# A change to a kernel

A Trainium2 kernel in raw Bass. Each change is traced through the code before it is run; then its result is given, and at the end why.

## The inputs

From the reference program:

~~~python
kernel_name = 'mk_decoder_postln_d4_seqx_r8_6d6d22'
~~~

The reference program's inputs, by name, type and shape:

~~~text
x: float32 [4, 512, 128]
ctx_1024: float32 [4, 154, 128]
mask_BxS2_if1: int32 [4, 154]
mask_BxSxS2_ik0: int32 [4, 512, 154]
mask_BxS2_bk0: bool [4, 154]
L0_attn_Wq: float32 [128, 128]
L0_attn_Wk: float32 [128, 128]
L0_attn_Wv: float32 [128, 128]
L0_xattn_w_q: float32 [128, 128]
L0_xattn_w_k: float32 [128, 128]
L0_xattn_w_v: float32 [128, 128]
L0_xattn_w_o: float32 [128, 128]
L0_ffn_gate_weight: float32 [16, 128]
L0_ffn_e_bias: float32 [16]
L0_ffn_gate_proj: float32 [16, 64, 128]
L0_ffn_up_proj: float32 [16, 64, 128]
L0_ffn_down_proj: float32 [16, 128, 64]
L1_attn_q_proj_weight: float32 [128, 128]
L1_attn_k_proj_weight: float32 [128, 128]
L1_attn_v_proj_weight: float32 [128, 128]
L1_attn_o_proj_weight: float32 [128, 128]
L1_xattn_Wq: float32 [128, 128]
L1_xattn_Wkv: float32 [16, 128]
L1_xattn_Wc: float32 [128, 128]
L1_ffn_ln_g: float32 [128]
L1_ffn_ln_b: float32 [128]
L1_ffn_attn_w: float32 [128, 128]
L1_ffn_attn_b: float32 [128]
L1_ffn_gate_w: float32 [128, 8]
L1_ffn_w1: float32 [8, 128, 512]
L1_ffn_b1: float32 [8, 512]
L1_ffn_w2: float32 [8, 512, 128]
L1_ffn_b2: float32 [8, 128]
L1_ffn_next_w: float32 [128, 128]
L1_ffn_next_b: float32 [128]
L2_attn_wq1: float32 [16, 128, 8]
L2_attn_wk1: float32 [16, 128, 8]
L2_attn_wq2: float32 [16, 128, 8]
L2_attn_wk2: float32 [16, 128, 8]
L2_attn_wv: float32 [16, 128, 8]
L2_attn_ln_gamma: float32 [128]
L2_attn_ln_beta: float32 [128]
L2_attn_lamb: float32 []
L2_xattn_W_kv: float32 [128, 256]
L2_xattn_b_kv: float32 [256]
L2_xattn_W_q: float32 [128, 128]
L2_xattn_b_q: float32 [128]
L2_xattn_W_o: float32 [128, 128]
L2_xattn_b_o: float32 [128]
L2_ffn_gate_w: float32 [128, 64]
L2_ffn_shared_gate_w: float32 [128, 1]
L2_ffn_shared_gate_up_w: float32 [128, 512]
L2_ffn_shared_down_w: float32 [256, 128]
L2_ffn_expert_gate_up_w: float32 [64, 128, 128]
L2_ffn_expert_down_w: float32 [64, 64, 128]
L3_attn_Wqkv: float32 [384, 128]
L3_attn_bqkv: float32 [384]
L3_attn_Wproj: float32 [128, 128]
L3_attn_bproj: float32 [128]
L3_attn_scale: float32 []
L3_xattn_ln_x_g: float32 [128]
L3_xattn_ln_x_b: float32 [128]
L3_xattn_ln_l_g: float32 [128]
L3_xattn_ln_l_b: float32 [128]
L3_xattn_q_gamma: float32 [64]
L3_xattn_k_gamma: float32 [64]
L3_xattn_W_q: float32 [128, 128]
L3_xattn_W_kv: float32 [128, 256]
L3_xattn_W_out: float32 [128, 128]
L3_xattn_b_out: float32 [128]
L3_ffn_Wqkv: float32 [6, 128, 3072]
L3_ffn_q_scale: float32 [6, 64]
L3_ffn_k_scale: float32 [6, 64]
L3_ffn_Wo: float32 [6, 1024, 128]
L3_ffn_ln_g: float32 [6, 128]
L3_ffn_ln_b: float32 [6, 128]
L3_ffn_W1: float32 [6, 128, 682]
L3_ffn_b1: float32 [6, 682]
L3_ffn_W2: float32 [6, 341, 128]
L3_ffn_b2: float32 [6, 128]
~~~

## The kernel

This version passes the check below. Parts that the changes do not touch are left out, as marked.

~~~python
from contextlib import ExitStack
import concourse.bass as bass
from concourse import mybir
F32 = mybir.dt.float32
BF16 = mybir.dt.bfloat16
I32 = mybir.dt.int32
U32 = mybir.dt.uint32
ALU = mybir.AluOpType
ACT = mybir.ActivationFunctionType
AX = mybir.AxisListType
P = 128
B, S, D = 4, 512, 128
CTX = 154
T = B * S
QT = S // P
NT = T // P
WINDOW = 32
H, DH = 16, 8
PAIRS = H // 2
EPS = 1e-5
MASKED = -1e20
KT_CTX = ((0, P), (P, CTX - P))
KT_SELF = tuple((P * i, P) for i in range(QT))
STAGES = tuple(range(12))
Q_PIECES = (0, 0, 1, 1, 0, 2)
K_PIECES = (0, 1, 0, 1, 2, 0)
MAX_ROW = DH * len(Q_PIECES)
KEY_BIAS_ROW = MAX_ROW + 3
def ds(start, size):
    return bass.ds(start, size)
_USED = {}
def room(nc, stack):
    def sbuf(name, shape, dtype=F32):
        _USED[name] = n = _USED.get(name, 0) + 1
        return stack.enter_context(nc.sbuf_tensor(f"{name}_{n}", shape, dtype))
    return sbuf
def signals(nc, stack, *names):
    handles = {}
    for name in (*names, "held"):
        _USED[name] = n = _USED.get(name, 0) + 1
        handles[name] = stack.enter_context(nc.semaphore(f"{name}_{n}"))
    return handles
# ... lines 43 to 45 left out
        def _(sp):
            for handle in s.values():
                sp.sem_clear(handle)
def hold(engine, s, sem, value):
    engine.wait_ge(sem, value)
    engine.sem_inc(s["held"], 1)
class Chain:
    def __init__(self, engine, sem, before=0):
        self.engine, self.sem, self.before, self.n = engine, sem, before, 0
# ... lines 55 to 62 left out
    sbuf = room(nc, stack)
# ... lines 64 to 66 left out
    g.ident = sbuf("identity", [P, P])
    g.ident_bf = sbuf("identity_bf", [P, P], BF16)
# ... lines 69 to 72 left out
    g.select_q = sbuf("select_q", [P, 3, PAIRS * P], BF16)
    g.select_k = sbuf("select_k", [P, 3, PAIRS * P], BF16)
    g.ones_pattern = sbuf("ones_pattern", [1, P], BF16)
    g.max_pattern = sbuf("max_pattern", [6, P], BF16)
    g.ones_bf = sbuf("ones_bf", [1, S], BF16)
# ... lines 78 to 81 left out
    g.bank = [stack.enter_context(nc.psum_tensor(f"bank{i}", [P, S], F32)) for i in range(8)]
# ... lines 83 to 88 left out
            def _(sp):
                sp.dma_start(g.x[:, :, :], io["x"].rearrange("b (t p) d -> p (b t) d", p=P)).then_inc(s["loaded"], 16)
                sp.dma_start(g.xT[:, :], io["xT"]).then_inc(s["loaded"], 16)
                sp.dma_start(g.ctxT[:, :], io["ctxT"]).then_inc(s["loaded"], 16)
                sp.dma_start(g.ident[:, :], io["c_ident"]).then_inc(s["loaded"], 16)
                sp.wait_ge(s["loaded"], 64)
# ... lines 95 to 111 left out
            def _(act):
                act.wait_ge(s["filled"], 4)
                nc.scalar.activation(g.warm[:, :], g.zero[:, :], ACT.Exp).then_inc(s["filled"], 1)
        clear(nc, s)
def finish(nc, g, source, y, w_out=None, bias_row=None):
    moved = source != "tokens"
    with ExitStack() as stack:
        sbuf = room(nc, stack)
# ... lines 120 to 130 left out
        with nc.Block() as block:
# ... lines 132 to 181 left out
            def _(act):
                with act.Fori(0, B // 2) as i:
                    for u in range(2):
                        if moved:
                            b = i * 2 + u
                            src = y[:, ds(b * S, S)] if source == "transposed" else y[:, ds(b * QT, QT), :]
                            dst = y_now[:, u, :]
                            if source == "heads":
                                dst = dst.rearrange("p (t d) -> p t d", t=QT)
# ... lines 191 to 201 left out
            def _(dve):
                with dve.Fori(0, B // 2) as i:
# ... lines 204 to 217 left out
                    for u in range(2):
# ... lines 219 to 221 left out
                        for t in range(QT):
                            nc.vector.tensor_scalar(new[:, u, t, :], z[:, u, t, :], moments[:, u, t, 0:1],
                                                    rstd[:, u, t:t + 1], ALU.subtract, ALU.mult).then_inc(s["new_ready"], 1)
# ... lines 225 to 232 left out
    def __init__(self, w, context, parts, bias=None):
        self.w, self.context, self.parts, self.bias = w, context, parts, bias
class Values:
    def __init__(self, w, context, rows, bias_row=None):
        self.w, self.context, self.rows, self.bias_row = w, context, rows, bias_row
def project(nc, g, projections, values):
    with ExitStack() as stack:
        sbuf = room(nc, stack)
        nk = CTX if values.context else S
        whole = g.ctxT if values.context else g.xT
# ... lines 243 to 249 left out
        with nc.Block() as block:
            @block.gpsimd
            def _(pool):
                with pool.Fori(0, B // 2) as i:
                    for u in range(2):
                        b = i * 2 + u
                        hold(pool, s, s["values_ready"], b + 1)
                        nc.gpsimd.tensor_copy(src[u][:, :], whole[:, ds(b * nk, nk)]).then_inc(s["src_copied"], 1)
            @block.tensor
            def _(pe):
                def products(b, v):
# ... lines 261 to 271 left out
                    for t, (first, count) in enumerate(tiles):
                        lhs = src[v][:, first:first + count]
# ... lines 274 to 280 left out
                pe.sem_inc(s["values_ready"], 2)
# ... lines 282 to 288 left out
            def _(act):
                with act.Fori(0, B // 2) as i:
                    for v in range(2):
                        b = i * 2 + v
                        for j, job in enumerate(projections):
                            u, k = j % 2, (CTX if job.context else S)
                            bias = g.zero[:, 0:1] if job.bias is None else job.bias[:, 0:1]
# ... lines 296 to 303 left out
                            nc.scalar.activation(job.parts[:, 1, ds(b * k, k)], rest[:, u, 0:k],
                                                 ACT.Copy).then_inc(s["second_ready"], 1)
            @block.vector
            def _(dve):
                with dve.Fori(0, B // 2) as i:
                    for v in range(2):
                        b = i * 2 + v
                        for j, job in enumerate(projections):
                            u, k = j % 2, (CTX if job.context else S)
                            here = ds(b * k, k)
                            dve.wait_ge(s["full_ready"], b * n + (j + 1))
                            dve.wait_ge(s["first_ready"], b * n + (j + 1))
                            nc.vector.tensor_tensor(rest[:, u, 0:k], full[:, u, 0:k], job.parts[:, 0, here],
                                                    ALU.subtract).then_inc(s["rest_ready"], 1)
                            dve.wait_ge(s["second_ready"], b * n + (j + 1))
                            nc.vector.tensor_tensor(job.parts[:, 2, here], rest[:, u, 0:k], job.parts[:, 1, here],
                                                    ALU.subtract).then_inc(s["third_ready"], 1)
                            dve.wait_ge(s["third_ready"], b * n + (j + 1))
                        dve.wait_ge(s["values_ready"], b + 3)
                        for t, (first, count) in enumerate(tiles):
                            src_v = g.bank[4 * v + 2][0:count, t * P:(t + 1) * P].rearrange("p (h d) -> p h d", h=H)
                            dst = values.rows[0:count, ds((b * len(tiles) + t) * H, H), 0:DH]
                            nc.vector.tensor_copy(dst, src_v).then_inc(s["values_stored"], 1)
        clear(nc, s)
def attend(nc, g, q_parts, k_parts, rows, out, context, causal=False, key_bias=None, mask=None):
# ... lines 329 to 424 stand in the diff
                                       start=False, stop=True, skip_group_check=True)
            if mask:
                ins = nc.tensor.matmul(bank[:, :], g.ident_bf[0:kn, :], mask[k][0:kn, ds(b * S, S)],
                                       start=False, stop=True, skip_group_check=True)
            if key_bias is not None:
# ... lines 430 to 623 stand in the diff
        s = signals(nc, stack, "loaded", "filled")
        with nc.Block() as block:
            @block.sync
            def _(sp):
                for dst, src in copies:
                    sp.dma_start(dst, src).then_inc(s["loaded"], 16)
                sp.wait_ge(s["loaded"], 16 * len(copies))
            @block.vector
            def _(dve):
                for buffers, value in ((ones, 1.0), (zeros, 0.0)):
                    for dst in buffers:
                        nc.vector.memset(dst, value).then_inc(s["filled"], 1)
        clear(nc, s)
def flat_bias(key_bias):
    return key_bias[:, :, :].rearrange("o b k -> o (b k)")
def context_attention_0(nc, g, io):
    with ExitStack() as stack:
        sbuf = room(nc, stack)
        w = {n: sbuf(f"w_{n}", [P, D]) for n in ("q", "k", "v", "o")}
        q_parts = sbuf("q_parts", [P, 3, T], BF16)
        k_parts = sbuf("k_parts", [P, 3, B * CTX], BF16)
        rows = sbuf("value_rows", [P, B * len(KT_CTX) * H, DH + 1])
        out = sbuf("heads_out", [P, NT, D])
# ... lines 647 to 651 left out
        with ExitStack() as inner:
            s = signals(nc, inner, "biased")
            with nc.Block() as block:
                @block.vector
                def _(dve):
                    nc.vector.tensor_scalar(key_bias[:, :, 0:CTX], keep[:, :].rearrange("o (b k) -> o b k", b=B),
                                            0.0, MASKED, ALU.is_equal, ALU.mult).then_inc(s["biased"], 1)
            clear(nc, s)
        project(nc, g, [Projection(w["q"], False, q_parts), Projection(w["k"], True, k_parts)],
                Values(w["v"], True, rows))
        attend(nc, g, q_parts, k_parts, rows, out, context=True, key_bias=flat_bias(key_bias))
        finish(nc, g, "heads", out, w["o"])
def causal_attention_1(nc, g, io):
    with ExitStack() as stack:
        sbuf = room(nc, stack)
        w = {n: sbuf(f"w_{n}", [P, D]) for n in ("q", "k", "v", "o")}
        q_parts = sbuf("q_parts", [P, 3, T], BF16)
        k_parts = sbuf("k_parts", [P, 3, T], BF16)
# ... lines 670 to 672 left out
        project(nc, g, [Projection(w["q"], False, q_parts), Projection(w["k"], False, k_parts)],
                Values(w["v"], False, rows))
        attend(nc, g, q_parts, k_parts, rows, out, context=False, causal=True)
        finish(nc, g, "heads", out, w["o"])
def remembered_attention_1(nc, g, io):
    with ExitStack() as stack:
        sbuf = room(nc, stack)
        w = {n: sbuf(f"w_{n}", [P, D]) for n in ("q", "k", "v", "o")}
        q_parts = sbuf("q_parts", [P, 3, T], BF16)
        k_parts = sbuf("k_parts", [P, 3, B * CTX], BF16)
# ... lines 683 to 699 left out
                def _(dve):
                    for i in range(B * 2):
                        n = KT_CTX[i % 2][1]
                        v = rows[0:n, i * H:(i + 1) * H, :]
                        nc.vector.tensor_scalar(v, v, taken[0:n, i:i + 1], None, ALU.mult).then_inc(s["weighted"], 1)
            clear(nc, s)
        attend(nc, g, q_parts, k_parts, rows, out, context=True, key_bias=flat_bias(key_bias))
        finish(nc, g, "heads", out, w["o"])
def count_best_rows(nc, g, w_q, iota, ones_column, key_bias, taken):
    with ExitStack() as stack:
        sbuf = room(nc, stack)
# ... lines 711 to 713 left out
        at = sbuf("best_at", [P, QT])
# ... lines 715 to 739 left out
            def _(act):
                with act.Fori(0, B) as b:
                    act.wait_ge(s["q_ready"], b + 1)
                    nc.scalar.activation(qT[:, :], g.bank[0][:, :], ACT.Copy).then_inc(s["q_copied"], 1)
# ... lines 744 to 767 left out
        sbuf = room(nc, stack)
# ... lines 769 to 783 left out
        sbuf = room(nc, stack)
# ... lines 785 to 792 left out
            def _(pool):
                with pool.Fori(0, B) as b:
                    hold(pool, s, s["moments_done"], b * QT + QT)
                    nc.gpsimd.tensor_scalar(shifted[:, :], moments[:, :, 1], EPS, None, ALU.add).then_inc(s["shift_done"], 1)
                    hold(pool, s, s["shift_done"], b + 1)
                    nc.gpsimd.tensor_tensor(rstd[:, :], shifted[:, :], g.power[:, 0:QT], ALU.pow).then_inc(s["rstd_done"], 1)
# ... lines 799 to 830 left out
def context_attention_2(nc, g, io):
    with ExitStack() as stack:
        sbuf = room(nc, stack)
        w = {n: sbuf(f"w_{n}", [P, D]) for n in ("q", "k", "v", "o")}
        q_parts = sbuf("q_parts", [P, 3, T], BF16)
        k_parts = sbuf("k_parts", [P, 3, B * CTX], BF16)
# ... lines 837 to 841 left out
        mask = [sbuf(f"mask{i}", [n, T], BF16) for i, (_, n) in enumerate(KT_CTX)]
# ... lines 843 to 851 left out
                def _(dve):
                    for i in range(2):
                        nc.vector.tensor_scalar(mask[i][:, :], keep[i][:, :], 0.0, MASKED, ALU.is_equal,
                                                ALU.mult).then_inc(s["masked"], 1)
# ... lines 856 to 858 left out
        attend(nc, g, q_parts, k_parts, rows, out, context=True, mask=mask)
        finish(nc, g, "heads", out, w["o"], b_o)
def spread_experts(nc, g, combine, n_experts, parts):
    with ExitStack() as stack:
        sbuf = room(nc, stack)
        split = sbuf("split", [P, 3, NT, n_experts], BF16)
        left = sbuf("split_left", [P, NT, n_experts])
# ... lines 866 to 868 left out
            def _(dve):
                chain = Chain(dve, s["split_done"])
                chain.step(nc.vector.tensor_copy(split[:, 0], combine[:, :, :]))
                chain.step(nc.vector.tensor_tensor(left[:, :, :], combine[:, :, :], split[:, 0], ALU.subtract))
                chain.step(nc.vector.tensor_copy(split[:, 1], left[:, :, :]))
                chain.step(nc.vector.tensor_tensor(split[:, 2], left[:, :, :], split[:, 1], ALU.subtract))
# ... lines 875 to 887 left out
            def _(act):
                for n in range(3 * B):
                    j, b = n % 3, n // 3
                    act.wait_ge(s["turned"], n + 1)
                    nc.scalar.activation(parts[0:n_experts, j, b * S:(b + 1) * S], g.bank[n % 4][0:n_experts, :],
                                         ACT.Copy).then_inc(s["stored"], 1)
# ... lines 894 to 899 left out
            def _(pe):
                for t in range(NT):
                    ins = nc.tensor.matmul(g.bank[t // QT][:, (t % QT) * P:(t % QT) * P + n_out],
                                           g.xT[:, t * P:(t + 1) * P], w[:, 0:n_out], start=True, stop=True)
                    if t % QT == QT - 1:
                        ins.then_inc(s["ready"], 1)
            @block.vector
            def _(dve):
                for b in range(B):
                    dve.wait_ge(s["ready"], b + 1)
                    src = g.bank[b][:, :].rearrange("p (t e) -> p t e", t=QT)[:, :, 0:n_out]
                    nc.vector.tensor_copy(logits[:, b * QT:(b + 1) * QT, :], src).then_inc(s["stored"], 1)
# ... lines 912 to 936 left out
        self.count = sbuf("top_count", [P, NT])
def experts(nc, g, weights, n_pairs, n_experts, parts, select, yT):
    half = T // 2
    with ExitStack() as stack:
        sbuf = room(nc, stack)
# ... lines 942 to 945 left out
        nothing = sbuf("nothing", [P, S], BF16)
# ... lines 947 to 1036 left out
def grouped_experts_0(nc, g, io):
    E, G, K = 16, 4, 4
    with ExitStack() as stack:
        sbuf = room(nc, stack)
# ... lines 1041 to 1059 left out
                def _(act):
                    nc.scalar.activation(scores[:, :, :], logits[:, :, :], ACT.Exp, scale=-1.0).then_inc(s["exp_done"], 1)
# ... lines 1062 to 1098 left out
def limited_experts_2(nc, g, io):
    E, K, CAPACITY = 64, 8, 64
    C = E + 1
    n_pairs = E // 2 + 2
    with ExitStack() as stack:
        sbuf = room(nc, stack)
# ... lines 1105 to 1126 left out
                def _(act):
                    nc.scalar.activation(combine[:, :, E], logits[:, :, E], ACT.Exp, scale=-1.0).then_inc(s["exp_done"], 1)
                    act.wait_ge(s["shifted"], 2)
                    nc.scalar.activation(probs[:, :, :], logits[:, :, 0:E], ACT.Exp).then_inc(s["exp_done"], 1)
# ... lines 1131 to 1177 left out
def fixed_experts_1(nc, g, io):
    E, F = 8, 4
    PACK = 2 * F * P + F + 1
    with ExitStack() as stack:
        sbuf = room(nc, stack)
# ... lines 1183 to 1253 left out
                def _(act):
                    with act.Fori(0, B // 2) as i:
                        for u in range(2):
                            act.wait_ge(s["turned"], i * 2 + u + 1)
                            nc.scalar.activation(znT[:, u, :], g.bank[u][:, :], ACT.Identity, bias=columns[:, 1:2],
                                                 scale=columns[:, 0:1]).then_inc(s["scaled"], 1)
# ... lines 1260 to 1338 left out
        sbuf = room(nc, stack)
# ... lines 1340 to 1371 left out
                act.sem_inc(s["out_done"], 1)
# ... lines 1373 to 1413 left out
        sbuf = room(nc, stack)
# ... lines 1415 to 1433 left out
                def _(pe):
                    pe.wait_ge(s["summed"], 2)
                    nc.tensor.matmul(g.bank[0][:, 0:1], all_ones[:, :], absolute[:, :], start=True,
                                     stop=True).then_inc(s["total"], 1)
# ... lines 1438 to 1444 left out
        block = size // 2
# ... lines 1446 to 1450 left out
    part = view[:, :, first:first + count]
# ... lines 1452 to 1458 left out
        sbuf = room(nc, stack)
# ... lines 1460 to 1467 left out
        minus_max, threshold, count = (sbuf(f"srt_{n}", [P, QT]) for n in ("minus_max", "threshold", "count"))
# ... lines 1469 to 1476 left out
            def _(pool):
                with pool.Fori(0, B // 2) as i:
                    for u in range(2):
                        nc.gpsimd.tensor_copy(src[u][:, :], g.xT[:, ds((i * 2 + u) * S, S)]).then_inc(s["src_copied"], 1)
                    hold(pool, s, s["v_ready"], i * 2 + 2)
# ... lines 1482 to 1605 left out
                        nc.vector.tensor_scalar(minus_max[:, :], first, -1.0, None, ALU.mult).then_inc(s["max_done"], 1)
# ... lines 1607 to 1636 left out
def latent_attention_3(nc, g, io):
    HEADS, WIDE = 2, 64
    TILES = QT + 2
    SELF, ALL = S, S + CTX
    with ExitStack() as stack:
        sbuf = room(nc, stack)
# ... lines 1643 to 1648 left out
        context = sbuf("context", [P, B, 2, D])
# ... lines 1650 to 1660 left out
        maxima, minus_max = sbuf("lat_maxima", [P, 2, 2]), sbuf("lat_minus_max", [P, 2])
        probs = [sbuf(f"lat_probs{u}", [P, ALL]) for u in range(2)]
# ... lines 1663 to 1750 left out
                act.sem_inc(s["exp_done"], 4)
# ... lines 1752 to 1782 left out
                dve.sem_inc(s["out_done"], 2)
# ... lines 1784 to 1819 left out
                        nc.vector.tensor_reduce(maxima[:, u, 0:1], g.bank[2 * u][:, 0:SELF], AX.X, ALU.max).then_inc(s["max_done"], 1)
                        nc.vector.tensor_reduce(maxima[:, u, 1:2], g.bank[2 * u + 1][:, 0:CTX], AX.X, ALU.max).then_inc(s["max_done"], 1)
# ... lines 1822 to 1842 left out
def local_attention_layers_3(nc, g, io):
    LAYERS, HEADS, WIDE = 6, 16, 64
    HP = HEADS * WIDE // P
# ... lines 1846 to 1848 left out
    NC = len(CHUNKS)
    KEYS = WINDOW + P
    PACK = 2 * INNER + NC * P + 2 * NC + 3
    half = WIDE // 2
    TURNED = ((3, 4), (5, 3))
    DIRECT = ((4, 5), (3, 4))
    with ExitStack() as stack:
        sbuf = room(nc, stack)
# ... lines 1857 to 1873 left out
        minus_max, max_left = sbuf("loc_minus_max", [P, QT, 2]), sbuf("loc_max_left", [P, QT, 2])
        max_parts = sbuf("loc_max_parts", [P, QT, 64], BF16)
        max_rows = sbuf("loc_max_rows", [P, S + WINDOW], BF16)
# ... lines 1877 to 1879 left out
        probs = sbuf("loc_probs", [P, 2, 2, 2 * KEYS])
        sum_log, sum_inv = sbuf("loc_sum_log", [P, S]), sbuf("loc_sum_inv", [P, S])
        headsT = sbuf("loc_headsT", [P, HP * S])
# ... lines 1883 to 1886 left out
        inner = [sbuf(f"loc_inner{c}", [P, S]) for c in range(NC)]
        W2_AT = 2 * INNER
        B1_AT = W2_AT + NC * P
        G_AT = B1_AT + 2 * NC
# ... lines 1891 to 1959 left out
                    nc.gpsimd.tensor_copy(pieces[0], minus_max[:, :, :]).then_inc(s["first_done"], 1)
# ... lines 1961 to 1964 left out
                    nc.gpsimd.tensor_copy(pieces[1], max_left[:, :, :]).then_inc(s["second_done"], 1)
# ... lines 1966 to 2399 left out
            def _(sp):
                sp.dma_start(out.rearrange("b (t p) d -> p (b t) d", p=P), g.x[:, :, :]).then_inc(s["stored"], 16)
                sp.wait_ge(s["stored"], 16)
# ... lines 2403 to 2408 left out
    for name, pieces in (("c_select_q", Q_PIECES), ("c_select_k", K_PIECES)):
# ... lines 2410 to 2419 left out
        for part in range(3):
# ... lines 2421 to 2423 left out
    later = np.triu(np.full((P, P), MASKED, np.float32), 1)
# ... lines 2425 to 2439 left out
    at = np.arange(S, dtype=np.float32)
# ... lines 2441 to 2525 left out
~~~

## The check

Each version is built for the chip and then run in the instruction-level simulator with its race detector on. The run must end, and the outputs must be finite and agree with the reference within bounds. A version can fail by a data race, a semaphore race, a deadlock, NaN or inf, wrong values, a read of memory that it has not written, or a refusal by the build. The simulator fills memory that was never written with NaN and refuses most reads of bytes that still belong to an earlier tile.

## Change 1, to the kernel above

~~~diff
--- before.py
+++ after.py
@@ -329,96 +329,108 @@
     nk = CTX if context else S
     ktiles = KT_CTX if context else KT_SELF
     n_kt = len(ktiles)
-    direct_steps = [(e, (2 * q, 2 * q + 1)) for q in range(2) for e in range(2)] if context else \
-                   [(e, (q,)) for q in range(QT) for e in range(2)]
-    turned_steps = [(e, k) for k in range(n_kt) for e in range(2)]
-    nd, nt = len(direct_steps), len(turned_steps)
-    assert nd == nt
-    part = nt // 2
+    direct_steps = ((0, 1), (2, 3)) if context else tuple((q,) for q in range(QT))
+    C = n_kt
+    assert len(direct_steps) == C
     plain = not (causal or mask or key_bias is not None)
     scale = 1.0 / float(DH) ** 0.5
     COLS = 32
+    LAG = 2
+    RING = 4
+    QUAD = PAIRS // 2
     with ExitStack() as stack:
         sbuf = room(nc, stack)
-        q_stack = [sbuf(f"q_stack{u}", [P, S], BF16) for u in range(2)]
-        k_stack = [sbuf(f"k_stack{u}", [P, n_kt * P], BF16) for u in range(2)]
+        q_stack = [sbuf(f"q_stack{u}", [P, S], BF16) for u in range(RING)]
+        k_stack = [sbuf(f"k_stack{u}", [P, n_kt * P], BF16) for u in range(RING)]
         minus_max = sbuf("minus_max", [P, 2, 2, QT])
         max_left = sbuf("max_left", [P, 2, 2, QT])
-        max_parts = sbuf("max_parts", [P, 2, 3, 2, QT], BF16)
+        max_parts = sbuf("max_parts", [P, 2, 2, 3, QT], BF16)
         max_rows = sbuf("max_rows", [6, S], BF16)
-        probs = [sbuf(f"probs{i}", [P, S]) for i in range(nt)]
+        probs = [[sbuf(f"probs{i}_{e}", [P, S]) for e in range(2)] for i in range(RING)]
         pair_rows = [sbuf(f"pair_rows{u}", [P, n_kt, 2, COLS]) for u in range(2)]
         headsT = sbuf("headsT", [P, S])
         recip = sbuf("recip", [P, QT, 4])
-        s = signals(nc, stack, "stack_ready", "q_stacked", "k_stacked", "direct_ready", "max_done",
+        s = signals(nc, stack, "q_built", "k_built", "q_stacked", "k_stacked", "direct_ready", "max_done",
                     "first_done", "left_done", "second_done", "third_done", "max_turned", "max_rows_done",
-                    "q_max_ready", "q_max_stacked", "turned_ready", "exp_done", "values_done", "headsT_copied",
+                    "max_sent", "turned_ready", "exp_done", "values_done", "headsT_copied",
                     "heads_ready", "recip_done", "out_done", "filled", "rows_copied")
+        fills = RING + 2 * RING + 2
         tile_rows = rows[:, :, :].rearrange("p (k h) d -> p k h d", h=H)
-        q_bank, k_bank = (g.bank[0], g.bank[1]), g.bank[2]
+        q_bank, k_bank, x_bank = g.bank[0], g.bank[1], g.bank[2]
         d_bank, t_bank, o_bank = (g.bank[3], g.bank[4]), (g.bank[5], g.bank[6]), g.bank[7]
-        heads_view = k_bank[:, :].rearrange("p (q j d) -> p q j d", q=QT, j=4)
-        def pe_build_q(pe, b, a, u):
-            cols = ds(b * S, S)
+        heads_view = x_bank[:, :].rearrange("p (q j d) -> p q j d", q=QT, j=4)
+        def after(engine, name, count):
+            if not isinstance(count, int) or count > 0:
+                engine.wait_ge(s[name], count)
+        def pairs_of(slot, engine):
+            slot(0, 0, 0)
+            with engine.Fori(0, B - 1) as b:
+                for a in range(1, PAIRS):
+                    slot(b * PAIRS + a, b, a)
+                slot(b * PAIRS + PAIRS, b + 1, 0)
+            for a in range(1, PAIRS):
+                slot((B - 1) * PAIRS + a, B - 1, a)
+        def later(b, a, ahead):
+            if a + ahead < PAIRS:
+                return b, a + ahead
+            return None if isinstance(b, int) and b == B - 1 else (b + 1, a + ahead - PAIRS)
+        def quads_before(b, a):
+            return b * QUAD + (a - 1) // 2
+        def pe_build(pe, n, b, a):
+            after(pe, "q_stacked", n)
             for piece in range(3):
-                nc.tensor.matmul(q_bank[u][:, :], g.select_q[:, piece, ds(a * P, P)], q_parts[:, piece, cols],
-                                 start=(piece == 0), stop=(piece == 2), skip_group_check=True)
-        def pe_build_k(pe, b, a):
-            cols = ds(b * nk, nk)
+                ins = nc.tensor.matmul(q_bank[:, :], g.select_q[:, piece, ds(a * P, P)], q_parts[:, piece, ds(b * S, S)],
+                                       start=(piece == 0), stop=(piece == 2), skip_group_check=True)
+            ins.then_inc(s["q_built"], 1)
+            after(pe, "k_stacked", n)
             for piece in range(3):
-                nc.tensor.matmul(k_bank[:, 0:nk], g.select_k[:, piece, ds(a * P, P)], k_parts[:, piece, cols],
+                nc.tensor.matmul(k_bank[:, 0:nk], g.select_k[:, piece, ds(a * P, P)], k_parts[:, piece, ds(b * nk, nk)],
                                  start=(piece == 0), stop=False, skip_group_check=True)
-            ins = nc.tensor.matmul(k_bank[:, 0:nk], g.ones_pattern[0:1, :], g.ones_bf[0:1, 0:nk],
-                                   start=False, stop=True, skip_group_check=True)
-            ins.then_inc(s["stack_ready"], 1)
-        def pe_direct(pe, b, u, n, step):
-            e, qs = direct_steps[step]
+            nc.tensor.matmul(k_bank[:, 0:nk], g.ones_pattern[0:1, :], g.ones_bf[0:1, 0:nk],
+                             start=False, stop=True, skip_group_check=True).then_inc(s["k_built"], 1)
+        def pe_direct(pe, n, b, ring, k, e):
             rows_e = slice(64 * e, 64 * e + 64)
-            if step == 0:
+            if k == 0 and e == 0:
                 pe.wait_ge(s["q_stacked"], n + 1)
                 pe.wait_ge(s["k_stacked"], n + 1)
-            pe.wait_ge(s["max_done"], n * nd + (step + 1))
-            bank = d_bank[step % 2]
+            pe.wait_ge(s["max_done"], n * 2 * C + (2 * k + e + 3))
+            bank = d_bank[e]
+            qs = direct_steps[k]
             for i, q in enumerate(qs):
                 keys = (q + 1) * P if causal else nk
                 dst = bank[:, i * nk:i * nk + keys]
-                ins = nc.tensor.matmul(dst, q_stack[u][rows_e, q * P:(q + 1) * P], k_stack[u][rows_e, 0:keys],
+                ins = nc.tensor.matmul(dst, q_stack[ring][rows_e, q * P:(q + 1) * P], k_stack[ring][rows_e, 0:keys],
                                        start=True, stop=plain, skip_group_check=True)
                 if causal:
                     ins = nc.tensor.matmul(bank[:, q * P:(q + 1) * P], g.ident_bf[:, :], g.causal_q[:, :],
                                            start=False, stop=True, skip_group_check=True)
                 if mask:
-                    for k, (k0, kn) in enumerate(ktiles):
+                    for kt, (k0, kn) in enumerate(ktiles):
                         ins = nc.tensor.matmul(bank[:, i * nk + k0:i * nk + k0 + kn],
-                                               mask[k][0:kn, ds(b * S + q * P, P)], g.ident_bf[0:kn, 0:kn],
+                                               mask[kt][0:kn, ds(b * S + q * P, P)], g.ident_bf[0:kn, 0:kn],
                                                start=False, stop=True, skip_group_check=True)
                 if key_bias is not None:
                     ins = nc.tensor.matmul(dst, g.ones_bf[0:1, 0:P], key_bias[0:1, ds(b * n_kt * P, nk)],
                                            start=False, stop=True, skip_group_check=True)
             ins.then_inc(s["direct_ready"], 1)
-        def pe_max_rows(pe, u, n, quad):
-            pe.wait_ge(s["third_done"], n + 3)
-            if quad is not None:
-                pe.wait_ge(s["out_done"], quad + 1)
+        def pe_max_rows(pe, n, u, quads):
+            pe.wait_ge(s["third_done"], n + 1)
+            after(pe, "max_rows_done", n)
+            pe.wait_ge(s["out_done"], quads + 1)
             for q in range(QT):
-                lhs = max_parts[:, u, :, :, q].rearrange("p a e -> p (a e)")
-                ins = nc.tensor.matmul(k_bank[0:6, q * P:(q + 1) * P], lhs, g.ident_bf[:, :],
+                lhs = max_parts[:, u, :, :, q].rearrange("p e a -> p (e a)")
+                ins = nc.tensor.matmul(x_bank[0:6, q * P:(q + 1) * P], lhs, g.ident_bf[:, :],
                                        start=True, stop=True, skip_group_check=True)
             ins.then_inc(s["max_turned"], 1)
-        def pe_max(pe, u, n):
-            pe.wait_ge(s["max_rows_done"], n + 1)
-            nc.tensor.matmul(q_bank[u][:, :], g.max_pattern[0:6, :], max_rows[0:6, :],
-                             start=False, stop=True, skip_group_check=True).then_inc(s["q_max_ready"], 1)
-        def pe_turned(pe, b, u, n, step):
-            e, k = turned_steps[step]
+        def pe_turned(pe, n, b, ring, k, e):
             k0, kn = ktiles[k]
             q0 = k0 if causal else 0
             rows_e = slice(64 * e, 64 * e + 64)
-            if step == 0:
-                pe.wait_ge(s["q_max_stacked"], n + 1)
-            pe.wait_ge(s["exp_done"], n * nt + (step + 1))
-            bank = t_bank[step % 2]
-            ins = nc.tensor.matmul(bank[:, q0:S], k_stack[u][rows_e, k0:k0 + P], q_stack[u][rows_e, q0:S],
+            if k == 0 and e == 0:
+                pe.wait_ge(s["max_sent"], n * 32 + 32)
+            pe.wait_ge(s["exp_done"], n * 2 * C + (2 * k + e + 3))
+            bank = t_bank[e]
+            ins = nc.tensor.matmul(bank[:, q0:S], k_stack[ring][rows_e, k0:k0 + P], q_stack[ring][rows_e, q0:S],
                                    start=True, stop=plain, skip_group_check=True)
             if causal:
                 ins = nc.tensor.matmul(bank[:, q0:q0 + P], g.ident_bf[:, :], g.causal_k[:, :],
@@ -430,194 +442,204 @@
                 ins = nc.tensor.matmul(bank[:, :], key_bias[0:1, ds(b * n_kt * P + k0, P)], g.ones_bf[0:1, :],
                                        start=False, stop=True, skip_group_check=True)
             ins.then_inc(s["turned_ready"], 1)
-        def pe_values(pe, u, n, quad, half):
-            if half == 0:
+        def pe_values(pe, n, a, k):
+            u = a % 2
+            if k == 0:
                 pe.wait_ge(s["rows_copied"], n + 1)
-                if u == 0:
-                    pe.wait_ge(s["headsT_copied"], quad + 1)
-            pe.wait_ge(s["exp_done"], n * nt + (part * (half + 1) + 2))
-            for step in range(part * half, part * (half + 1)):
-                e, k = turned_steps[step]
-                q0 = ktiles[k][0] if causal else 0
+                pe.wait_ge(s["headsT_copied"], n + 1)
+            pe.wait_ge(s["exp_done"], n * 2 * C + (2 * k + 6))
+            q0 = ktiles[k][0] if causal else 0
+            for e in range(2):
                 at = 64 * u + COLS * e
-                ins = nc.tensor.matmul(o_bank[at:at + COLS, q0:S], pair_rows[u][:, k, e, :], probs[step][:, q0:S],
+                ins = nc.tensor.matmul(o_bank[at:at + COLS, q0:S], pair_rows[u][:, k, e, :],
+                                       probs[(a * C + k) % RING][e][:, q0:S],
                                        start=(k == 0), stop=(k == n_kt - 1), skip_group_check=True)
             ins.then_inc(s["values_done"], 1)
-        def pe_turn_heads(pe, quad):
-            pe.wait_ge(s["headsT_copied"], quad + 2)
+        def pe_turn_heads(pe, n, rows_before):
+            pe.wait_ge(s["headsT_copied"], n + 2)
+            pe.wait_ge(s["max_rows_done"], rows_before)
             for q in range(QT):
-                ins = nc.tensor.transpose(k_bank[:, q * P:(q + 1) * P], headsT[:, q * P:(q + 1) * P], g.ident[:, :])
+                ins = nc.tensor.transpose(x_bank[:, q * P:(q + 1) * P], headsT[:, q * P:(q + 1) * P], g.ident[:, :])
             ins.then_inc(s["heads_ready"], 1)
-        def act_step(act, n, step):
-            e, k = turned_steps[step]
+        def act_exp(act, n, a, k):
             k0, kn = ktiles[k]
             q0 = k0 if causal else 0
-            act.wait_ge(s["turned_ready"], n * nt + (step + 1))
-            act.wait_ge(s["values_done"], n * 2 + (step // part + 2))
-            nc.scalar.activation(probs[step][0:kn, q0:S], t_bank[step % 2][0:kn, q0:S], ACT.Exp,
-                                 scale=scale).then_inc(s["exp_done"], 1)
-        def act_build(act, u, n):
-            act.wait_ge(s["stack_ready"], n + 1)
-            nc.scalar.activation(q_stack[u][:, :], q_bank[u][:, :], ACT.Copy).then_inc(s["q_stacked"], 1)
-        def act_max(act, u, n):
-            act.wait_ge(s["q_max_ready"], n + 1)
-            nc.scalar.activation(q_stack[u][:, :], q_bank[u][:, :], ACT.Copy).then_inc(s["q_max_stacked"], 1)
-        def act_heads(act, quad):
-            act.wait_ge(s["values_done"], quad * 4 + 7)
-            act.wait_ge(s["out_done"], quad + 1)
-            nc.scalar.activation(headsT[:, :], o_bank[:, :], ACT.Copy).then_inc(s["headsT_copied"], 1)
-        def dve_build(dve, u, n):
-            dve.wait_ge(s["stack_ready"], n + 1)
-            nc.vector.tensor_copy(k_stack[u][:, 0:nk], k_bank[:, 0:nk]).then_inc(s["k_stacked"], 1)
-        def dve_direct(dve, u, n, step):
-            e, qs = direct_steps[step]
-            if step == 0:
-                dve.wait_ge(s["third_done"], n + 1)
-            dve.wait_ge(s["direct_ready"], n * nd + (step + 1))
-            keys = (qs[0] + 1) * P if causal else nk
-            view = d_bank[step % 2][:, 0:len(qs) * keys].rearrange("p (q k) -> p q k", q=len(qs))
-            nc.vector.tensor_reduce(minus_max[:, u, e, qs[0]:qs[0] + len(qs)], view, AX.X, ALU.max,
-                                    negate=True).then_inc(s["max_done"], 1)
-        def dve_max(dve, u, n):
-            dve.wait_ge(s["max_turned"], n + 3)
-            nc.vector.tensor_copy(max_rows[0:6, :], k_bank[0:6, :]).then_inc(s["max_rows_done"], 1)
-        def dve_out(dve, b, j, quad):
-            dve.wait_ge(s["heads_ready"], quad + 1)
+            for e in range(2):
+                act.wait_ge(s["turned_ready"], n * 2 * C + (2 * k + e + 1))
+                act.wait_ge(s["values_done"], n * C + (k + 2))
+                nc.scalar.activation(probs[(a * C + k) % RING][e][0:kn, q0:S], t_bank[e][0:kn, q0:S], ACT.Exp,
+                                     scale=scale).then_inc(s["exp_done"], 1)
+        def act_stack(act, n, ring):
+            act.wait_ge(s["q_built"], n + 1)
+            nc.scalar.activation(q_stack[ring][:, :], q_bank[:, :], ACT.Copy).then_inc(s["q_stacked"], 1)
+        def act_rows(act, n):
+            act.wait_ge(s["max_turned"], n + 3)
+            after(act, "max_sent", n * 32)
+            nc.scalar.activation(max_rows[0:6, :], x_bank[0:6, :], ACT.Copy).then_inc(s["max_rows_done"], 1)
+        def act_heads(act, n, a, quads):
+            u = a % 2
+            act.wait_ge(s["values_done"], n * C + (C + 5))
+            act.wait_ge(s["heads_ready"], quads + 1)
+            half = slice(64 * u, 64 * u + 64)
+            nc.scalar.activation(headsT[half, :], o_bank[half, :], ACT.Copy).then_inc(s["headsT_copied"], 1)
+        def dve_stack(dve, n, ring):
+            dve.wait_ge(s["k_built"], n + 1)
+            nc.vector.tensor_copy(k_stack[ring][:, 0:nk], k_bank[:, 0:nk]).then_inc(s["k_stacked"], 1)
+        def dve_max(dve, n, u, k):
+            qs = direct_steps[k]
+            for e in range(2):
+                if k == 0 and e == 0:
+                    after(dve, "third_done", n - 1)
+                dve.wait_ge(s["direct_ready"], n * 2 * C + (2 * k + e + 1))
+                keys = (qs[0] + 1) * P if causal else nk
+                view = d_bank[e][:, 0:len(qs) * keys].rearrange("p (q k) -> p q k", q=len(qs))
+                nc.vector.tensor_reduce(minus_max[:, u, e, qs[0]:qs[0] + len(qs)], view, AX.X, ALU.max,
+                                        negate=True).then_inc(s["max_done"], 1)
+        def dve_out(dve, b, j, quads):
+            dve.wait_ge(s["heads_ready"], quads + 2)
             nc.vector.reciprocal(recip[:, :, :], heads_view[:, :, :, DH]).then_inc(s["recip_done"], 1)
-            dve.wait_ge(s["recip_done"], quad + 1)
+            dve.wait_ge(s["recip_done"], quads + 1)
             dst = out[:, ds(b * QT, QT), ds(j * 4 * DH, 4 * DH)].rearrange("p q (j d) -> p q j d", j=4)
             nc.vector.tensor_tensor(dst, heads_view[:, :, :, 0:DH],
                                     recip[:, :, :].unsqueeze(3).to_broadcast([P, QT, 4, DH]),
                                     ALU.mult).then_inc(s["out_done"], 1)
         def pool_rows(pool, b, a, u, n):
-            hold(pool, s, s["values_done"], n * 2 + 1)
+            hold(pool, s, s["values_done"], n * C + (5 - C))
             nc.gpsimd.tensor_copy(pair_rows[u][:, :, :, 0:DH + 1],
                                   tile_rows[:, ds(b * n_kt, n_kt), ds(a * 2, 2), :]).then_inc(s["rows_copied"], 1)
         def pool_max(pool, u, n):
-            hold(pool, s, s["max_done"], n * nd + (nd + 2))
+            hold(pool, s, s["max_done"], n * 2 * C + (2 * C + 4))
             hold(pool, s, s["max_turned"], n + 1)
-            m, left, pieces = minus_max[:, u], max_left[:, u], max_parts[:, u]
-            nc.gpsimd.tensor_copy(pieces[:, 0], m).then_inc(s["first_done"], 1)
+            m, left = minus_max[:, u], max_left[:, u]
+            pieces = [max_parts[:, u, :, i, :] for i in range(3)]
+            nc.gpsimd.tensor_copy(pieces[0], m).then_inc(s["first_done"], 1)
             hold(pool, s, s["first_done"], n + 1)
-            nc.gpsimd.tensor_tensor(left, m, pieces[:, 0], ALU.subtract).then_inc(s["left_done"], 1)
+            nc.gpsimd.tensor_tensor(left, m, pieces[0], ALU.subtract).then_inc(s["left_done"], 1)
             hold(pool, s, s["left_done"], n + 1)
-            nc.gpsimd.tensor_copy(pieces[:, 1], left).then_inc(s["second_done"], 1)
+            nc.gpsimd.tensor_copy(pieces[1], left).then_inc(s["second_done"], 1)
             hold(pool, s, s["second_done"], n + 1)
-            nc.gpsimd.tensor_tensor(pieces[:, 2], left, pieces[:, 1], ALU.subtract).then_inc(s["third_done"], 1)
-        last = PAIRS - 1
+            nc.gpsimd.tensor_tensor(pieces[2], left, pieces[1], ALU.subtract).then_inc(s["third_done"], 1)
         with nc.Block() as block:
+            @block.sync
+            def _(sp):
+                with sp.Fori(0, B) as b:
+                    with sp.Fori(0, PAIRS // RING) as m:
+                        for ring in range(RING):
+                            n = b * PAIRS + m * RING + ring
+                            hold(sp, s, s["max_rows_done"], n + 1)
+                            for e in range(2):
+                                row = 64 * e + MAX_ROW
+                                sp.dma_start(q_stack[ring][row:row + 3, :],
+                                             max_rows[3 * e:3 * e + 3, :]).then_inc(s["max_sent"], 16)
             @block.tensor
             def _(pe):
-                def pair(b, u, n, quad, following, first=False):
-                    pe_max_rows(pe, u, n, quad if u else None)
-                    if following:
-                        pe_build_q(pe, *following, 1 - u)
-                    pe_max(pe, u, n)
-                    if following:
-                        pe_build_k(pe, *following)
-                    for half in range(2):
-                        for step in range(part * half, part * (half + 1)):
-                            pe_turned(pe, b, u, n, step)
-                            if following:
-                                pe_direct(pe, following[0], 1 - u, n + 1, step)
-                    if u == 0 and not first:
-                        if following:
-                            pe.wait_ge(s["k_stacked"], n + 2)
-                        pe_turn_heads(pe, quad - 1)
-                    pe_values(pe, u, n, quad, 0)
-                    pe_values(pe, u, n, quad, 1)
+                def lagged(n, b, a, k):
+                    if k >= LAG:
+                        pe_values(pe, n, a, k - LAG)
+                    elif isinstance(n, int) and n == 0:
+                        return
+                    else:
+                        pe_values(pe, n - 1, (a - 1) % PAIRS, C - LAG + k)
+                def slot(n, b, a):
+                    after_rows, after_build = C // 2 - 1, C // 2 if C > 2 else 0
+                    for k in range(C):
+                        for e in range(2):
+                            pe_turned(pe, n, b, a % RING, k, e)
+                        ahead = later(b, a, 2)
+                        if ahead:
+                            for e in range(2):
+                                pe_direct(pe, n + 2, ahead[0], (a + 2) % RING, k, e)
+                        lagged(n, b, a, k)
+                        if k == after_rows and later(b, a, 1):
+                            pe_max_rows(pe, n + 1, (a + 1) % 2, quads_before(b, a) if a or not isinstance(n, int) else 0)
+                        if k == after_build and later(b, a, 3):
+                            pe_build(pe, n + 3, *later(b, a, 3))
+                    if a % 2 == 0 and not (isinstance(n, int) and n == 0):
+                        pe_turn_heads(pe, n, n + 2)
                 pe.sem_inc(s["max_turned"], 2)
-                pe.sem_inc(s["values_done"], 3)
-                pe.wait_ge(s["filled"], 4 + nt)
-                pe_build_q(pe, 0, 0, 0)
-                pe_build_k(pe, 0, 0)
-                for step in range(nd):
-                    pe_direct(pe, 0, 0, 0, step)
-                pair(0, 0, 0, 0, (0, 1), first=True)
-                def inner(b):
-                    with pe.Fori(0, PAIRS // 2 - 1) as m:
-                        n, quad = b * PAIRS + m * 2, b * (PAIRS // 2) + m
-                        pair(b, 1, n + 1, quad, (b, m * 2 + 2))
-                        pair(b, 0, n + 2, quad + 1, (b, m * 2 + 3))
-                with pe.Fori(0, B - 1) as b:
-                    inner(b)
-                    n, quad = b * PAIRS + last, b * (PAIRS // 2) + (PAIRS // 2 - 1)
-                    pair(b, 1, n, quad, (b + 1, 0))
-                    pair(b + 1, 0, n + 1, quad + 1, (b + 1, 1))
-                inner(B - 1)
-                n, quad = B * PAIRS - 1, B * (PAIRS // 2) - 1
-                pair(B - 1, 1, n, quad, None)
-                pe_turn_heads(pe, quad)
+                pe.sem_inc(s["values_done"], 5)
+                pe.sem_inc(s["heads_ready"], 1)
+                pe.wait_ge(s["filled"], fills)
+                pe_build(pe, 0, 0, 0)
+                pe_build(pe, 1, 0, 1)
+                for k in range(C):
+                    for e in range(2):
+                        pe_direct(pe, 0, 0, 0, k, e)
+                pe_build(pe, 2, 0, 2)
+                for k in range(C):
+                    for e in range(2):
+                        pe_direct(pe, 1, 0, 1, k, e)
+                pe_max_rows(pe, 0, 0, 0)
+                pairs_of(slot, pe)
+                n = B * PAIRS - 1
+                for k in range(C - LAG, C):
+                    pe_values(pe, n, PAIRS - 1, k)
+                pe_turn_heads(pe, n + 1, n + 1)
             @block.scalar
             def _(act):
-                def pair(u, n, quad, following=True, first=False):
-                    act_max(act, u, n)
-                    if following:
-                        act_build(act, 1 - u, n + 1)
-                    for step in range(nt):
-                        if step == part and u == 0 and not first:
-                            act_heads(act, quad - 1)
-                        act_step(act, n, step)
-                act.sem_inc(s["exp_done"], 2)
-                act.sem_inc(s["headsT_copied"], 1)
-                act_build(act, 0, 0)
-                pair(0, 0, 0, first=True)
-                def inner(b):
-                    with act.Fori(0, PAIRS // 2 - 1) as m:
-                        n, quad = b * PAIRS + m * 2, b * (PAIRS // 2) + m
-                        pair(1, n + 1, quad)
-                        pair(0, n + 2, quad + 1)
-                with act.Fori(0, B - 1) as b:
-                    inner(b)
-                    n, quad = b * PAIRS + last, b * (PAIRS // 2) + (PAIRS // 2 - 1)
-                    pair(1, n, quad)
-                    pair(0, n + 1, quad + 1)
-                inner(B - 1)
-                pair(1, B * PAIRS - 1, B * (PAIRS // 2) - 1, following=False)
-                act_heads(act, B * (PAIRS // 2) - 1)
+                def slot(n, b, a):
+                    first = isinstance(n, int) and n == 0
+                    act_exp(act, n, a, 0)
+                    if C > 2:
+                        act_exp(act, n, a, 1)
+                    if later(b, a, 1):
+                        act_rows(act, n + 1)
+                    if C > 2:
+                        if not first:
+                            act_heads(act, n - 1, a - 1, quads_of(b, a - 1))
+                        act_exp(act, n, a, 2)
+                    if later(b, a, 3):
+                        act_stack(act, n + 3, (a + 3) % RING)
+                    act_exp(act, n, a, C - 1)
+                    if C == 2 and not first:
+                        act_heads(act, n - 1, a - 1, quads_of(b, a - 1))
+                def quads_of(b, a):
+                    return b * QUAD + a // 2
+                act.sem_inc(s["exp_done"], 4)
+                act.sem_inc(s["headsT_copied"], 2)
+                for n in range(3):
+                    act_stack(act, n, n)
+                act_rows(act, 0)
+                pairs_of(slot, act)
+                n = B * PAIRS - 1
+                act_heads(act, n, PAIRS - 1, n // 2)
             @block.gpsimd
             def _(pool):
-                pool.sem_inc(s["third_done"], 2)
-                pool.wait_ge(s["filled"], 4 + nt)
+                pool.wait_ge(s["filled"], fills)
                 with pool.Fori(0, B) as b:
                     with pool.Fori(0, PAIRS // 2) as m:
                         for u in range(2):
-                            pool_max(pool, u, b * PAIRS + m * 2 + u)
-                            pool_rows(pool, b, m * 2 + u, u, b * PAIRS + m * 2 + u)
+                            n = b * PAIRS + m * 2 + u
+                            pool_max(pool, u, n)
+                            pool_rows(pool, b, m * 2 + u, u, n)
             @block.vector
             def _(dve):
-                def pair(b, u, n, quad, following=True, first=False, before=None):
-                    dve_max(dve, u, n)
-                    if following:
-                        dve_build(dve, 1 - u, n + 1)
-                        for step in range(nd):
-                            dve_direct(dve, 1 - u, n + 1, step)
-                    if u == 0 and not first:
-                        dve_out(dve, *before, quad - 1)
-                dve.sem_inc(s["max_done"], 2)
+                def slot(n, b, a):
+                    for k in range(C):
+                        if k == C - 1 and later(b, a, 3):
+                            dve_stack(dve, n + 3, (a + 3) % RING)
+                        if later(b, a, 2):
+                            dve_max(dve, n + 2, a % 2, k)
+                    if a == 0 and not (isinstance(n, int) and n == 0):
+                        dve_out(dve, b - 1, QUAD - 1, b * QUAD - 1)
+                    elif a % 2 == 0 and a:
+                        dve_out(dve, b, a // 2 - 1, b * QUAD + (a // 2 - 1))
+                dve.sem_inc(s["max_done"], 4)
                 dve.sem_inc(s["out_done"], 1)
-                for buffer in (*k_stack, *pair_rows, *probs):
-                    whole = buffer[:, :] if buffer in k_stack or buffer in probs else \
-                        buffer[:, :, :, :].rearrange("p k e d -> p (k e d)")
-                    nc.vector.memset(whole, 0.0).then_inc(s["filled"], 1)
-                dve.wait_ge(s["filled"], 4 + nt)
-                dve_build(dve, 0, 0)
-                for step in range(nd):
-                    dve_direct(dve, 0, 0, step)
-                pair(0, 0, 0, 0, first=True)
-                def inner(b):
-                    with dve.Fori(0, PAIRS // 2 - 1) as m:
-                        n, quad = b * PAIRS + m * 2, b * (PAIRS // 2) + m
-                        pair(b, 1, n + 1, quad)
-                        pair(b, 0, n + 2, quad + 1, before=(b, m))
-                with dve.Fori(0, B - 1) as b:
-                    inner(b)
-                    n, quad = b * PAIRS + last, b * (PAIRS // 2) + (PAIRS // 2 - 1)
-                    pair(b, 1, n, quad)
-                    pair(b + 1, 0, n + 1, quad + 1, before=(b, PAIRS // 2 - 1))
-                inner(B - 1)
-                pair(B - 1, 1, B * PAIRS - 1, B * (PAIRS // 2) - 1, following=False)
-                dve_out(dve, B - 1, PAIRS // 2 - 1, B * (PAIRS // 2) - 1)
+                for buffer in (*k_stack, *(buffer for couple in probs for buffer in couple)):
+                    nc.vector.memset(buffer[:, :], 0.0).then_inc(s["filled"], 1)
+                for buffer in pair_rows:
+                    nc.vector.memset(buffer[:, :, :, :], 0.0).then_inc(s["filled"], 1)
+                dve.wait_ge(s["filled"], fills)
+                dve_stack(dve, 0, 0)
+                dve_stack(dve, 1, 1)
+                for k in range(C):
+                    dve_max(dve, 0, 0, k)
+                dve_stack(dve, 2, 2)
+                for k in range(C):
+                    dve_max(dve, 1, 1, k)
+                pairs_of(slot, dve)
+                dve_out(dve, B - 1, QUAD - 1, B * QUAD - 1)
         clear(nc, s)
 def load(nc, g, copies, ones=(), zeros=()):
     with ExitStack() as stack:
~~~

### Trace

1. The diff touches only `attend`.
 - Constants: `direct_steps` per tile; `C` is 4 (self) or 2 (context); `LAG` 2, `RING` 4, `QUAD` 4.
 - Buffers: `q_stack`, `k_stack` ×4, `probs` 4×2, `max_parts` reordered.
 - Semaphores: `q_built`, `k_built`, `max_sent` are new; `stack_ready`, `q_max_*` go.
 - Banks: q 0, k 1, x 2 (max rows and heads), d 3-4, t 5-6, o 7.
 - PE: `pe_build`, `pe_direct`, `pe_max_rows`, `pe_turned`, `pe_values`, `pe_turn_heads`; `pe_max` is removed.
 - ACT, DVE and Pool helpers get new counts; a sync block sends `max_rows` into `q_stack` by DMA.
 - The PE, ACT and DVE programs become `slot` driven by `pairs_of`, with prologue and tail.

2. Space and operands. Each added stack buffer is 1024 bytes per partition, 4 KiB in all; `probs` stays at 8×2 KiB for C=4 and grows by 8 KiB for C=2. The whole total cannot be formed. The DMA is bf16 to bf16, SBUF to SBUF, on partitions 48-50 and 112-114, which is legal. `max_parts[:, u, :, :, q]` has steps 12 and 4, so "(e a)" merges, giving row 3e+a. The DMA reads `3*e:3*e+3`, which matches.

3. Are buffers filled before use? `fills` = 4+8+2 = 14; DVE issues 4 k_stack, 8 probs and 2 pair_rows memsets. PE, Pool and DVE wait for 14. ACT writes `q_stack` whole; its `probs` writes follow PE results. Closed. The hidden pattern constants decide that rows 48-50 of `k_stack` hold ones; the printed lines do not show them.

4. Can the DMAs and their semaphore race? For n=0, `max_rows_done` 1 starts two DMAs, `max_sent` reaches 32, and PE's `n * 32 + 32` is 32. `act_rows(1)` waits for 32 before rewriting `max_rows`, and sync sends pair 1 only after that. So one pair is in flight; n=31 needs the full 1024. The Trainium skill's DMA page warns about shared semaphores passing on partial counts; here every wait needs everything issued. The direct matmuls reading the same rows finish first, through `max_done`, `third_done`, `max_turned`.

5. Is the stack ring safe? `act_stack(n+3)` overwrites the slot of n-1. It waits for `q_built`, put on a build issued after turned(n-1). The skill's TensorE page says matmuls complete in program order, so this closes; `k_built` does the same for DVE. Bank 0 and bank 1 reuse waits `q_stacked`, `k_stacked` ≥ n.

6. Steps through d and t banks. With i = 2Cn+2k+e, turned needs exp i-2: 4+(i-2)+1 = i+3, as written. Direct gives the same. Values need 2Cn+2k+6, both exps. A probs slot needs values of step g-4: 5+(g-4)+1 = g+2, as written. `minus_max` reuse has `third_done` ≥ n-1; `max_parts` reuse has `max_turned` ≥ n+1 with 2 preset; `pair_rows` has nC+5-C. All agree.

7. Bank 7 and `headsT`. Pair n overwrites half u last used by n-2. `headsT_copied` ≥ n+1 with 2 preset means copies 0..n-2 are done. ACT reading the other half touches other quadrants. `act_heads` waits for `heads_ready` ≥ quads+1, so the previous quad's transposes have read `headsT`.

8. Does a slot deadlock? For C=4, PE runs k0, k1, max_rows(n+1), k2, build(n+3), k3. ACT runs exp0, exp1, rows(n+1), heads(n-1), exp2, stack(n+3), exp3. Turned k=3 needs exp2, which needs max_rows(n+1), already issued; heads(n-1) needs values(n-1,3), issued in k1. DVE stacks n+3 before its k=3 max, after build at k=2. Pool needs direct(n+1) from slot n-1. For C=2, max_rows and build follow k0, while ACT runs exp0, rows, stack, exp1, heads: consistent. The prologue also advances: build 1 needs stack 0, direct 0 needs stack 0 and DVE maxima. Slot 31 drops direct, rows and build on all engines alike. No cycle appears.

9. Bank 2, middle trip. Slot 2 ends with `pe_turn_heads(2, 4)`: copies 0-1 and rows 0-3 are done. DVE reads the bank in `dve_out` of quad 0, then `out_done` becomes 2. In slot 3 `pe_max_rows(4)` has `quads_before(0,3)` = 1 and waits for `out_done` ≥ 2. The next write therefore follows DVE's read. Slot 8 uses 4-1 = 3, and slot 9 uses 4, so it waits for ≥ 5 after quad 3. Also sound.

10. Bank 2, last trip. Who orders quad 14's read before quad 15's transposes? Slot 30 ends with `pe_turn_heads(30, 32)`, writing quad 14. DVE's slot 30 then runs `dve_out(…, 14)` on `heads_ready` ≥ 16, reading bank 2 twice and raising `out_done` to 16. In slot 31, b=3, a=7, `later(b, a, 1)` returns None, so the line `if k == after_rows and later(b, a, 1):` skips `pe_max_rows`, the only place with `pe.wait_ge(s["out_done"], quads + 1)`. Its last execution, max_rows(31) in slot 30, had `quads_before(3,6)` = 12+2 = 14 and waited for 15, covering quads 0-13 only.

11. Does another wait in the tail cover it? The tail issues values(31, ...) and `pe_turn_heads(32, 32)`, waiting for `headsT_copied` ≥ 34 and `max_rows_done` ≥ 32. The latter was met in slot 30. `act_heads(31)` waits for `values_done` and `heads_ready` ≥ 16, both PE increments. PE's turned waits depend on ACT and on a DMA sent before. DVE has no max or stack in slots 30 and 31 (`later` is None), so no DVE increment after quad 14's read reaches PE. The final transposes write bank 2 with nothing ordering them after that DVE read. The removed `pair` had `pe_max_rows` with `out_done` ≥ quad+1 for its last u=1 pair, which covered this; the wait left with it.

12. Weighing. Steady-state counts agree, and the DMA path is closed. The tail lacks the write-after-read edge on bank 2 on every schedule, in each `attend` call. In time DVE would probably finish well before, so values would likely be right and no hang is expected. A detector judging by order should report DVE's read of quad 14 against PE's last transposes. The forecast is a data race.

Verdict before the run: it fails with a data race (chance of passing: 8 in 100).

### Result

The version failed with a data race.

~~~text
PsumBankConflict: PSUM bank conflict (core 0): PE WRITE(bank2) and the earlier DVE READ(bank2) both use PSUM bank 2, partitions 0-31, and nothing orders them: the earlier instruction is DVE instruction #741 and engine PE is only synchronized with DVE instructions through #739.
Prior Instruction I-4351 : DVE TensorTensor wait:S[recip_done_1]>=15 out=[dt.float32@heads_out_1_set+1600:[[2048, 128], [128, 4], [1, 32]]] in=[dt.float32@bank2_set:[[512, 128], [32, 16], [1, 8]], dt.float32@recip_1_set:[[16, 128], [1, 16], [0, 8]]] op=AluOpType.mult  update:S[out_done_1]++1
Current Instruction I-3325 :  PE Matmult wait:S[max_rows_done_1]>=32 out=[dt.float32@bank2_set:[[512, 128], [1, 128]]] in=[dt.float32@identity_1_set:[[128, 128], [1, 128]], dt.float32@headsT_1_set:[[512, 128], [1, 128]]] start_tensor_calc=True stop_tensor_calc=True is_transpose=True tile_size=(128, 128) tile_position=(0, 0) 
~~~

## Trying a fix

Steps 10 and 11 found it: the PE transpose on bank 2 waiting for `max_rows_done` ≥ 32 is the tail's `pe_turn_heads`; the DVE read after `recip_done` ≥ 15 is quad 14's multiply. The tail must wait for `out_done` ≥ 16, which is `B * QUAD`.

~~~diff
--- before.py
+++ after.py
@@ -575,4 +575,5 @@
                 for k in range(C - LAG, C):
                     pe_values(pe, n, PAIRS - 1, k)
+                pe.wait_ge(s["out_done"], B * QUAD)
                 pe_turn_heads(pe, n + 1, n + 1)
             @block.scalar
~~~

With 1 preset, `out_done` reaches 16 exactly at quad 14's multiply, so the last transposes follow both DVE reads. Quad 14 needs only `heads_ready` 16, raised in slot 30, so no cycle arises; quad 15's increment comes later on DVE. Earlier quads keep their wait in `pe_max_rows`. The message shows the first `attend` call, so another call, of the other `C`, may still hide a fault; its counts recompute consistently. Chance of passing: 87 in 100.

The patched version passed the check.

The pass confirms the missing wait and shows no second fault in any `attend` call, for either value of `C`, in the simulator; the patched version was not run on a chip. The patch cures the fault with the one edge that the tail lacked. It gives up only the overlap of the last four transposes with DVE's reads of quad 14, which was the fault itself.

## Why change 1 failed

The rule that decides is the check's: two engines' accesses to one PSUM bank and quadrant must be ordered. The Trainium skill's PSUM page adds that the chip does not arbitrate and raises `PSUM_COLLISION` on simultaneous access. Before the change, the last `pair` still ran `pe_max_rows`, whose wait covered quad 14. PE runs all of slot 31 between quad 14's transposes and the last ones, but nothing makes DVE's reads of quad 14 end within that time. Whether the accesses would overlap on a chip is not settled (not run).

The trace in hindsight. The forecast was right, and steps 10 and 11 decided it. One side number in step 2 is false: "Each added stack buffer is 1024 bytes per partition, 4 KiB in all" holds for C=4 only; with C=2 an added `k_stack` is 512 bytes, so the four add 3 KiB. Step 3 left the pattern constants open because their lines are left out, and step 2 left the space total open. The patched version passing the check settles both doubts, and the DMA and deadlock questions of steps 4 and 8, for the simulator only.

To carry over. When a software pipeline is rewritten so that its last trip skips a stage, check which cross-engine waits sat inside that stage, and whether the tail's accesses to the memory that they guarded, here a PSUM bank, are still ordered after the other engine's last access, by a wait of their own or through a chain of other waits.
